# Row-maxima pass: key differences taken the other way round, pairing extended to the diagonal block, and the matching difference tiles in the head-split phase

A Trainium2 kernel in raw Bass, reviewed for correctness before it was run.

## The reference

~~~python
import numpy as np
import jax
import jax.numpy as jnp
def _softmax(x, axis=-1):
    return jax.nn.softmax(x, axis=axis)
def _gelu(x):
    return jax.nn.gelu(x, approximate=True)
def _silu(x):
    return jax.nn.silu(x)
def _sigmoid(x):
    return jax.nn.sigmoid(x)
def _layernorm(x, axis=-1, eps=1e-05):
    m = jnp.mean(x, axis=axis, keepdims=True)
    v = jnp.var(x, axis=axis, keepdims=True)
    return (x - m) / jnp.sqrt(v + eps)
def _scatter_add(tgt, idx, src, axis=0):
    return tgt.at[idx].add(src)
def _segment_sum(src, seg, n):
    return jax.ops.segment_sum(src, seg, n)
kernel_name = 'mk_adj_ffn_d2_adj_r2_7f5fae'
def setup_inputs(seed: int=0):
    np.random.seed(seed)
    _w = jnp.asarray
    def _rec_inputs():
        import jax
        import jax.numpy as jnp
        _gk = jax.random.key(seed)
        x = -0.0005207 + 1.001 * jax.random.normal(jax.random.fold_in(_gk, 1), (4096, 128), jnp.float32)
        _w = (1.0 + jnp.arange(4096, dtype=jnp.float32)) ** (-0.5)
        _w = _w / _w.mean()
        _pij = jnp.clip(0.00195312 * _w[:, None] * _w[None, :], 0.0, 1.0)
        _a = jax.random.uniform(jax.random.fold_in(_gk, 2), (4096, 4096)) < _pij
        _a = jnp.logical_or(_a, jnp.swapaxes(_a, -1, -2))
        _a = jnp.logical_or(_a, jnp.eye(4096, dtype=bool))
        _af = _a.astype(jnp.float32)
        _af = _af * jax.random.uniform(jax.random.fold_in(_gk, 3), (4096, 4096), jnp.float32, 0.05, 2.05)
        adj = _af
        return (x, adj)
    x, adj = _rec_inputs()
    def _L0_gnn_setup():
        import jax, jax.numpy as jnp
        import numpy as np
        N = 4096
        D = 128
        CUTOFF = 1.0
        MU = 1.0
        SIGMA = 0.5
        def sensitivity(r, mu, sigma):
            return jnp.exp(-(1.0 / r - 1.0 / mu) ** 2 / (2.0 * sigma * sigma))
        key = jax.random.key(seed)
        k_z, k_d, k_w = jax.random.split(key, 3)
        z = jax.random.normal(k_z, (N, D), dtype=jnp.float32)
        dist_matrix = jax.random.uniform(k_d, (N, N), dtype=jnp.float32) * 2.0 + 0.05
        W = jax.random.normal(k_w, (D, D), dtype=jnp.float32)
        B = jnp.zeros((D,), dtype=jnp.float32)
        return {'z': z, 'dist_matrix': dist_matrix, 'W': W, 'B': B}
    _L0_gnn_all = _L0_gnn_setup()
    _L0_gnn_in = {k: v for k, v in _L0_gnn_all.items() if k in ('W', 'B')}
    del _L0_gnn_all
    def _L0_ffn_setup():
        import jax, jax.numpy as jnp
        import numpy as np
        B, T, D, H, L = (16, 2048, 128, 128, 2)
        def _lstm(x, W_ih, W_hh, b_ih, b_hh):
            x_proj = jnp.einsum('btd,gd->btg', x, W_ih) + b_ih + b_hh
            h0 = jnp.zeros((x.shape[0], W_hh.shape[1]), x.dtype)
            c0 = jnp.zeros_like(h0)
            def step(carry, xp):
                h, c = carry
                gates = xp + h @ W_hh.T
                i, f, g, o = jnp.split(gates, 4, axis=-1)
                c = jax.nn.sigmoid(f) * c + jax.nn.sigmoid(i) * jnp.tanh(g)
                h = jax.nn.sigmoid(o) * jnp.tanh(c)
                return ((h, c), h)
            _, hs = jax.lax.scan(step, (h0, c0), jnp.swapaxes(x_proj, 0, 1))
            return jnp.swapaxes(hs, 0, 1)
        key = jax.random.key(seed)
        ks = jax.random.split(key, 9)
        s = 1.0 / np.sqrt(H)
        u = lambda k, shape: jax.random.uniform(k, shape, jnp.float32, -s, s)
        return {'x': jax.random.normal(ks[0], (B, T, D), jnp.float32), 'W_ih': u(ks[1], (4 * H, D)), 'W_hh': u(ks[2], (4 * H, H)), 'b_ih': u(ks[3], (4 * H,)), 'b_hh': u(ks[4], (4 * H,)), 'W_lin': u(ks[5], (L, H)), 'b_lin': u(ks[6], (L,)), 'fw_att': jnp.full((1, H), 0.001, jnp.float32), 'bw_att': jnp.full((1, H), 0.001, jnp.float32)}
    _L0_ffn_all = _L0_ffn_setup()
    _L0_ffn_in = {k: v for k, v in _L0_ffn_all.items() if k in ('W_ih', 'W_hh', 'b_ih', 'b_hh', 'W_lin', 'b_lin', 'fw_att', 'bw_att')}
    del _L0_ffn_all
    def _L1_gnn_setup():
        import jax, jax.numpy as jnp
        import numpy as np
        N, F, OUT = (4096, 128, 128)
        key = jax.random.key(seed)
        k1, k2, k3, k4 = jax.random.split(key, 4)
        features = jax.random.normal(k1, (N, F), dtype=jnp.float32)
        adj = jax.random.uniform(k2, (N, N), dtype=jnp.float32)
        gain = float(np.sqrt(2.0))
        b_n = gain * np.sqrt(6.0 / (F + F))
        neigh_W = jax.random.uniform(k3, (F, F), dtype=jnp.float32, minval=-b_n, maxval=b_n)
        b_l = gain * np.sqrt(6.0 / (2 * F + OUT))
        lin_W = jax.random.uniform(k4, (OUT, 2 * F), dtype=jnp.float32, minval=-b_l, maxval=b_l)
        return {'features': features, 'adj': adj, 'neigh_W': neigh_W, 'lin_W': lin_W}
    _L1_gnn_all = _L1_gnn_setup()
    _L1_gnn_in = {k: v for k, v in _L1_gnn_all.items() if k in ('neigh_W', 'lin_W')}
    del _L1_gnn_all
    def _L1_ffn_setup():
        import jax, jax.numpy as jnp
        import numpy as np
        B, T, C = (64, 192, 128)
        NH, NKV = (4, 2)
        HD = C // NH
        NREP = NH // NKV
        NE, TOPK = (8, 2)
        HID = int(8 / 3 * C)
        EPS_RMS = 1e-06
        def _rope_tables(t_len):
            inv_freq = 1.0 / 10000.0 ** (np.arange(0, HD, 2, dtype=np.float32) / HD)
            t = np.arange(t_len, dtype=np.float32)
            freqs = np.outer(t, inv_freq)
            emb = np.concatenate([freqs, freqs], axis=-1)
            return (jnp.asarray(np.cos(emb)), jnp.asarray(np.sin(emb)))
        def _rotate_half(x):
            h = x.shape[-1] // 2
            return jnp.concatenate([-x[..., h:], x[..., :h]], axis=-1)
        def _rmsnorm(v, w):
            return v * jax.lax.rsqrt(jnp.mean(v * v, axis=-1, keepdims=True) + EPS_RMS) * w
        key = jax.random.key(seed)
        ks = jax.random.split(key, 10)
        s = lambda k, shape: jax.random.normal(k, shape, jnp.float32) * 0.02
        return {'x': jax.random.normal(ks[0], (B, T, C), jnp.float32), 'ln1_w': jnp.ones((C,), jnp.float32), 'ln2_w': jnp.ones((C,), jnp.float32), 'wq': s(ks[1], (NH * HD, C)), 'wk': s(ks[2], (NKV * HD, C)), 'wv': s(ks[3], (NKV * HD, C)), 'wo': s(ks[4], (C, C)), 'router_w': s(ks[5], (NE, C)), 'w1': s(ks[6], (NE, HID, C)), 'w2': s(ks[7], (NE, C, HID)), 'w3': s(ks[8], (NE, HID, C))}
    _L1_ffn_all = _L1_ffn_setup()
    _L1_ffn_in = {k: v for k, v in _L1_ffn_all.items() if k in ('ln1_w', 'ln2_w', 'wq', 'wk', 'wv', 'wo', 'router_w', 'w1', 'w2', 'w3')}
    del _L1_ffn_all
    return {'x': x, 'adj': adj, 'L0_gnn_W': _L0_gnn_in['W'], 'L0_gnn_B': _L0_gnn_in['B'], 'L0_ffn_W_ih': _L0_ffn_in['W_ih'], 'L0_ffn_W_hh': _L0_ffn_in['W_hh'], 'L0_ffn_b_ih': _L0_ffn_in['b_ih'], 'L0_ffn_b_hh': _L0_ffn_in['b_hh'], 'L0_ffn_W_lin': _L0_ffn_in['W_lin'], 'L0_ffn_b_lin': _L0_ffn_in['b_lin'], 'L0_ffn_fw_att': _L0_ffn_in['fw_att'], 'L0_ffn_bw_att': _L0_ffn_in['bw_att'], 'L1_gnn_neigh_W': _L1_gnn_in['neigh_W'], 'L1_gnn_lin_W': _L1_gnn_in['lin_W'], 'L1_ffn_ln1_w': _L1_ffn_in['ln1_w'], 'L1_ffn_ln2_w': _L1_ffn_in['ln2_w'], 'L1_ffn_wq': _L1_ffn_in['wq'], 'L1_ffn_wk': _L1_ffn_in['wk'], 'L1_ffn_wv': _L1_ffn_in['wv'], 'L1_ffn_wo': _L1_ffn_in['wo'], 'L1_ffn_router_w': _L1_ffn_in['router_w'], 'L1_ffn_w1': _L1_ffn_in['w1'], 'L1_ffn_w2': _L1_ffn_in['w2'], 'L1_ffn_w3': _L1_ffn_in['w3']}
def reference(x, adj, L0_gnn_W, L0_gnn_B, L0_ffn_W_ih, L0_ffn_W_hh, L0_ffn_b_ih, L0_ffn_b_hh, L0_ffn_W_lin, L0_ffn_b_lin, L0_ffn_fw_att, L0_ffn_bw_att, L1_gnn_neigh_W, L1_gnn_lin_W, L1_ffn_ln1_w, L1_ffn_ln2_w, L1_ffn_wq, L1_ffn_wk, L1_ffn_wv, L1_ffn_wo, L1_ffn_router_w, L1_ffn_w1, L1_ffn_w2, L1_ffn_w3):
    import jax
    import jax.numpy as jnp
    def _L0_gnn_ref(z, dist_matrix, W, B):
        import jax, jax.numpy as jnp
        import numpy as np
        N = 4096
        D = 128
        CUTOFF = 1.0
        MU = 1.0
        SIGMA = 0.5
        def sensitivity(r, mu, sigma):
            return jnp.exp(-(1.0 / r - 1.0 / mu) ** 2 / (2.0 * sigma * sigma))
        msg = z @ W + B
        sens = sensitivity(dist_matrix, MU, SIGMA)
        weights = jnp.where(dist_matrix < CUTOFF, sens, 0.0)
        return weights @ msg
    def _L0_ffn_ref(x, W_ih, W_hh, b_ih, b_hh, W_lin, b_lin, fw_att, bw_att):
        import jax, jax.numpy as jnp
        import numpy as np
        B, T, D, H, L = (16, 2048, 128, 128, 2)
        def _lstm(x, W_ih, W_hh, b_ih, b_hh):
            x_proj = jnp.einsum('btd,gd->btg', x, W_ih) + b_ih + b_hh
            h0 = jnp.zeros((x.shape[0], W_hh.shape[1]), x.dtype)
            c0 = jnp.zeros_like(h0)
            def step(carry, xp):
                h, c = carry
                gates = xp + h @ W_hh.T
                i, f, g, o = jnp.split(gates, 4, axis=-1)
                c = jax.nn.sigmoid(f) * c + jax.nn.sigmoid(i) * jnp.tanh(g)
                h = jax.nn.sigmoid(o) * jnp.tanh(c)
                return ((h, c), h)
            _, hs = jax.lax.scan(step, (h0, c0), jnp.swapaxes(x_proj, 0, 1))
            return jnp.swapaxes(hs, 0, 1)
        lstm_out = _lstm(x, W_ih, W_hh, b_ih, b_hh)
        logits = jnp.einsum('bth,lh->btl', lstm_out, W_lin) + b_lin
        g = jax.lax.stop_gradient(jnp.argmax(logits, axis=-1).astype(lstm_out.dtype))[..., None]
        w = g * lstm_out
        inc = jnp.cumsum(w, axis=1)
        prefix = inc - w
        suffix = inc[:, -1:, :] - inc
        return 2.0 * lstm_out + prefix * fw_att + suffix * bw_att
    def _L1_gnn_ref(features, adj, neigh_W, lin_W):
        import jax, jax.numpy as jnp
        import numpy as np
        N, F, OUT = (4096, 128, 128)
        h = features @ neigh_W.T
        deg = adj.sum(axis=1, keepdims=True) + 1.0
        h = adj @ h / deg
        z = jnp.concatenate([features, h], axis=-1) @ lin_W.T
        return z
    def _L1_ffn_ref(x, ln1_w, ln2_w, wq, wk, wv, wo, router_w, w1, w2, w3):
        import jax, jax.numpy as jnp
        import numpy as np
        B, T, C = (64, 192, 128)
        NH, NKV = (4, 2)
        HD = C // NH
        NREP = NH // NKV
        NE, TOPK = (8, 2)
        HID = int(8 / 3 * C)
        EPS_RMS = 1e-06
        def _rope_tables(t_len):
            inv_freq = 1.0 / 10000.0 ** (np.arange(0, HD, 2, dtype=np.float32) / HD)
            t = np.arange(t_len, dtype=np.float32)
            freqs = np.outer(t, inv_freq)
            emb = np.concatenate([freqs, freqs], axis=-1)
            return (jnp.asarray(np.cos(emb)), jnp.asarray(np.sin(emb)))
        def _rotate_half(x):
            h = x.shape[-1] // 2
            return jnp.concatenate([-x[..., h:], x[..., :h]], axis=-1)
        def _rmsnorm(v, w):
            return v * jax.lax.rsqrt(jnp.mean(v * v, axis=-1, keepdims=True) + EPS_RMS) * w
        Bx, Tx, Cx = x.shape
        h = _rmsnorm(x, ln1_w)
        q = (h @ wq.T).reshape(Bx, Tx, NH, HD).transpose(0, 2, 1, 3)
        k = (h @ wk.T).reshape(Bx, Tx, NKV, HD).transpose(0, 2, 1, 3)
        v = (h @ wv.T).reshape(Bx, Tx, NKV, HD).transpose(0, 2, 1, 3)
        cos, sin = _rope_tables(Tx)
        cos, sin = (cos[None, None], sin[None, None])
        q = q * cos + _rotate_half(q) * sin
        k = k * cos + _rotate_half(k) * sin
        k = jnp.repeat(k, NREP, axis=1)
        v = jnp.repeat(v, NREP, axis=1)
        scores = jnp.einsum('bhtd,bhsd->bhts', q, k) / jnp.sqrt(jnp.float32(HD))
        causal = jnp.tril(jnp.ones((Tx, Tx), dtype=bool))
        scores = jnp.where(causal[None, None], scores, jnp.float32(-1e+30))
        att = jax.nn.softmax(scores, axis=-1)
        y = jnp.einsum('bhts,bhsd->bhtd', att, v).transpose(0, 2, 1, 3).reshape(Bx, Tx, Cx)
        x = x + y @ wo.T
        flat = _rmsnorm(x, ln2_w).reshape(-1, Cx)
        probs = jax.nn.softmax(flat @ router_w.T, axis=-1)
        tp, ti = jax.lax.top_k(probs, TOPK)
        tp = tp / (jnp.sum(tp, axis=-1, keepdims=True) + 1e-09)
        weights = jnp.sum(tp[..., None] * jax.nn.one_hot(ti, NE, dtype=flat.dtype), axis=1)
        out = jnp.zeros_like(flat)
        for e in range(NE):
            hh = jax.nn.silu(flat @ w1[e].T) * (flat @ w3[e].T)
            out = out + weights[:, e:e + 1] * (hh @ w2[e].T)
        return x + out.reshape(Bx, Tx, Cx)
    x = x + _L0_gnn_ref(_layernorm(x, axis=-1), adj, L0_gnn_W, L0_gnn_B)
    x = x + _L0_ffn_ref(_layernorm(x, axis=-1)[None], L0_ffn_W_ih, L0_ffn_W_hh, L0_ffn_b_ih, L0_ffn_b_hh, L0_ffn_W_lin, L0_ffn_b_lin, L0_ffn_fw_att, L0_ffn_bw_att)[0]
    x = x + _L1_gnn_ref(_layernorm(x, axis=-1), adj, L1_gnn_neigh_W, L1_gnn_lin_W)
    x = x + _L1_ffn_ref(_layernorm(x, axis=-1)[None], L1_ffn_ln1_w, L1_ffn_ln2_w, L1_ffn_wq, L1_ffn_wk, L1_ffn_wv, L1_ffn_wo, L1_ffn_router_w, L1_ffn_w1, L1_ffn_w2, L1_ffn_w3)[0]
    return x
_drawn_inputs = setup_inputs
def setup_inputs(seed=0):
    import zlib
    import numpy as np
    out = dict(_drawn_inputs(seed))
    spreads = {'L0_gnn_B': (0.0, 0.323),
     'L0_ffn_fw_att': (0.0010000000474974513, 0.6),
     'L0_ffn_bw_att': (0.0010000000474974513, 0.6),
     'L1_ffn_ln1_w': (1.0, 0.6),
     'L1_ffn_ln2_w': (1.0, 0.6)}
    factors = {'L0_ffn_W_ih': 3.372,
     'L0_ffn_W_hh': 8.0,
     'L0_ffn_b_ih': 8.0,
     'L0_ffn_b_hh': 8.0,
     'L0_ffn_W_lin': 8.0,
     'L0_ffn_b_lin': 8.0,
     'L1_ffn_wq': 8.0,
     'L1_ffn_wk': 8.0,
     'L1_ffn_wv': 8.0,
     'L1_ffn_wo': 8.0,
     'L1_ffn_router_w': 8.0,
     'L1_ffn_w1': 8.0,
     'L1_ffn_w2': 8.0,
     'L1_ffn_w3': 8.0}
    for name, (base, spread) in spreads.items():
        noise = np.random.default_rng([zlib.crc32(name.encode()), seed]).standard_normal(out[name].shape)
        drawn = base * np.exp(spread * noise) if base else spread * noise
        out[name] = jnp.asarray(drawn.astype(out[name].dtype))
    for name, factor in factors.items():
        out[name] = (out[name] * factor).astype(out[name].dtype)
    return out
~~~

## The kernel before

This version passed the check below.

Parts that the change does not touch are left out, as marked.

~~~python
import concourse.bass as bass
from concourse import mybir
from contextlib import ExitStack
import numpy as np
F32 = mybir.dt.float32
BF16 = mybir.dt.bfloat16
F16 = mybir.dt.float16
I32 = mybir.dt.int32
ACT = mybir.ActivationFunctionType
ALU = mybir.AluOpType
AX = mybir.AxisListType
RMAX = bass.bass_isa.ReduceOp.max
P = 128
N = 4096
NT = N // P
G = 512
NG = N // G
TPG = G // P
NHEAD, NKV, HD = 4, 2, 32
NE, HID = 8, 341
TINY = 1e-12
ROUTE_SCALE = 2.0 ** 12
VW = 3 * HD + 1
HCH = [(0, 128), (128, 128), (256, HID - 256)]
# ... lines 25 to 35 left out
class Phase:
# ... lines 37 to 44 left out
    def sb(self, name, shape, dt=F32):
        return self.stack.enter_context(self.nc.sbuf_tensor(f"{self.name}_{name}", shape, dt))
    def ps(self, name, shape, dt=F32):
        return self.stack.enter_context(self.nc.psum_tensor(f"{self.name}_{name}", shape, dt))
    def sem(self, name):
        s = self.nc.alloc_semaphore(f"{self.name}_{name}")
# ... lines 51 to 86 left out
def normalise(nc, name, T, src, dst, dst_t, rms_weight=None, eps=1e-5, tiles=NT, load=None):
    with Phase(nc, name) as ph:
# ... lines 89 to 105 left out
        def _(dve):
# ... lines 107 to 128 left out
            for t in range(tiles):
                if rms_weight is None:
                    nc.vector.tensor_scalar(dst[:, t, :], src[:, t, :], mv[:, t, 0:1], inv[:, t:t + 1],
                                            ALU.subtract, ALU.mult).then_inc(rows_ready, 1)
                else:
                    nc.vector.scalar_tensor_tensor(out=dst[:, t, :], in0=src[:, t, :], scalar=inv[:, t:t + 1],
# ... lines 135 to 152 left out
def normalise_twice(nc, T):
    with Phase(nc, "norm3") as ph:
# ... lines 155 to 168 left out
        def _(dve):
# ... lines 170 to 190 left out
            def rows(t):
                nc.vector.tensor_scalar(T.xn[:, t, :], T.x[:, t, :], mv[:, t, 0:1], inv[0][:, t:t + 1],
                                        ALU.subtract, ALU.mult).then_inc(rows_ready, 1)
            for t in range(TPG):
                rows(t)
# ... lines 196 to 221 left out
        def _(pool):
            nc.gpsimd.memset(T.ident16[:, :], 0.0).then_inc(zeroed, 1)
            nc.gpsimd.memset(T.future_keys[:, :, :], 0.0).then_inc(zeroed, 1)
            nc.gpsimd.memset(T.past_queries[:, :, :], 0.0).then_inc(zeroed, 1)
            pool.wait_ge(zeroed, 3)
# ... lines 227 to 259 left out
LEAD = 4
# ... lines 261 to 263 left out
def neighbour_product(nc, T):
    SB = 4
    NP = NT // SB
    NR = 4
# ... lines 268 to 337 left out
QUAD = 4
PERIOD = 16
PIECE = 52
NPIECE = 10
LAG = 13 * PERIOD
GATES = [0, 1, 2, 3]
FIRST_GUESS = float(0x5F3759DF)
def lstm(nc, T):
    NQ = NT * NT // QUAD
    QPT = NT // QUAD
    NRING = 4
    NH = 4
    HALF = G // 2
    with Phase(nc, "lstm") as ph:
# ... lines 352 to 408 left out
        def _(pe):
# ... lines 410 to 432 left out
            def beside(v):
                q, r = quad_at(v, 2), v % PERIOD
                if q is not None and r < QUAD:
                    t = q // QPT
                    pe.wait_ge(wt_ready, QUAD * q + r + 1)
                    first = q % QPT == 0 and r == 0
                    if first and t >= 1:
                        pe.wait_ge(x_added, t)
                    nc.tensor.matmul(acc[:, :], wt[:, q % 2, r, :], T.msg[:, (q % QPT) * QUAD + r, :],
# ... lines 442 to 448 left out
                t, i = divmod(v - LAG + 12, P)
                if 0 <= t < NT and i < 8:
                    if i == 0:
                        pe.wait_ge(xt_ready, t + 1)
# ... lines 453 to 461 left out
        def _(act):
# ... lines 463 to 486 left out
            def beside(v):
                r = v % PERIOD
                q = quad_at(v, -1)
                if q is not None and r in (1, 2):
                    shift(q, r - 1)
                q = quad_at(v, 0)
                if q is not None and r in (6, 11):
                    h = 0 if r == 6 else 1
                    c = slice(h * HALF, (h + 1) * HALF)
# ... lines 496 to 498 left out
                    nc.scalar.activation(sens[:, q % 2, c], rec[:, q % 2, c], ACT.Square,
                                         bias=-1.0).then_inc(sq_ready, 1)
                if q is not None and r in (7, 12):
                    h = 0 if r == 7 else 1
                    c = slice(h * HALF, (h + 1) * HALF)
# ... lines 504 to 516 left out
        def _(dve):
# ... lines 518 to 539 left out
            s.done(nc.vector.tensor_copy(wrec[:, 0, :, :], wtmp[:, :, :]))
            s.done(nc.vector.tensor_tensor(wrec[:, 1, :, :], wtmp[:, :, :], wrec[:, 0, :, :], ALU.subtract))
            s.done(nc.vector.memset(h_parts[:, :, :], -1.0))
            s.mark(nc.vector.memset(one_less[:, 0:1], -1.0))
# ... lines 544 to 548 left out
            def step(n):
# ... lines 550 to 556 left out
                nc.vector.tensor_tensor_scan(out=h[:, 0:3:2], data0=tanh_pair[:, :], data1=one_less[:, :], initial=1.0,
                                             op0=ALU.mult, op1=ALU.subtract).then_inc(high_ready, 1)
                dve.wait_ge(high_ready, n + 2)
                nc.vector.tensor_tensor_scan(out=h[:, 3:5], data0=tanh_pair[:, :], data1=h[:, 1:3], initial=1.0,
                                             op0=ALU.mult, op1=ALU.subtract).then_inc(low_ready, 1)
                nc.vector.tensor_scalar(T.hid_t[:, n:n + 1], tanh_o, 1.0, tanh_c, ALU.add, ALU.mult).then_inc(full_ready, 1)
                dve.wait_ge(c_ready, n + 1)
                nc.vector.tensor_scalar(tanhs[:, 3:4], c_twice, 0.5, None, ALU.mult).then_inc(c_kept, 1)
            def beside(v):
                r = v % PERIOD
                q = quad_at(v, 0)
                if q is not None and r < NPIECE:
                    c = slice(r * PIECE, min((r + 1) * PIECE, G)) if r != NPIECE - 1 else slice(r * PIECE, G)
                    dve.wait_ge(dist_ready, 2 * q + 1 if c.stop <= HALF else 2 * q + 2)
                    if r == 0 and q >= 2:
                        dve.wait_ge(sq_ready, 2 * (q - 1))
                    nc.vector.reciprocal(rec[:, q % 2, c], dist[:, q % 3, c]).then_inc(rec_ready, 1)
                q = quad_at(v, 1)
                if q is not None and NPIECE <= r < NPIECE + QUAD:
                    j = r - NPIECE
                    c = slice(j * P, (j + 1) * P)
# ... lines 578 to 614 left out
                if t is not None:
                    dve.wait_ge(inv_ready, t + 1)
                    if t >= 1:
                        dve.wait_ge(transposed, t)
                    nc.vector.tensor_scalar(row[:, :], T.x[:, t, :], mv[:, 0:1], inv[1][:, :], ALU.subtract,
                                            ALU.mult).then_inc(row_ready, 1)
            for v in range(LAG + N):
# ... lines 622 to 642 left out
def add_sequence_sums(nc, T):
    with Phase(nc, "sums") as ph:
# ... lines 645 to 692 left out
        def _(dve):
# ... lines 694 to 699 left out
            s.sync()
            s.mark(nc.vector.tensor_tensor(cols[:, 2:3], cols[:, 0:1], cols[:, 1:2], ALU.subtract))
            nc.vector.tensor_scalar(cols[:, 3:4], cols[:, 0:1], -1.0, None, ALU.mult).then_inc(ready, 1)
            for g in range(NG):
# ... lines 704 to 762 left out
def split_heads(nc, T):
    NQ, NK = NHEAD * HD, NKV * HD
    with Phase(nc, "heads") as ph:
# ... lines 766 to 775 left out
        sin = [ph.sb(f"sin{i}", [P, G]) for i in range(2)]
        q, qs = ([ph.sb(f"{n}{i}", [P, G]) for i in range(2)] for n in ("q", "qs"))
        k, ks = ([ph.sb(f"{n}{i}", [P, G]) for i in range(m)] for n, m in (("k", 3), ("ks", 2)))
        d = ph.sb("d", [P, G])
        d_high, d_low = ph.sb("d_high", [P, G], F16), ph.sb("d_low", [P, G], F16)
        d_ready, d_high_ready, d_low_ready, d_placed = (ph.sem(n) for n in ("d_ready", "d_high_ready", "d_low_ready", "d_placed"))
        q_high, q_low = ([ph.sb(f"{n}{i}", [P, G], F16) for i in range(2)] for n in ("q_high", "q_low"))
        k_high, k_low = ([ph.sb(f"{n}{i}", [P, G], F16) for i in range(2)] for n in ("k_high", "k_low"))
# ... lines 784 to 800 left out
            return slice(i * HD, (i + 1) * HD)
        @block.sync
        def _(sp):
            sp.dma_start(raw[:, :], T.D["wqk"]).then_inc(w_loaded, 16)
            sp.dma_start(ln[:, :], T.D["ln1"].broadcast_to([P, P])).then_inc(ln_loaded, 16)
            sp.dma_start(wv[:, :], T.D["wv"]).then_inc(wv_loaded, 16)
            def load_tables(g):
                if g >= 2:
                    sp.wait_ge(q_turned_by, g - 1)
                    sp.wait_ge(k_turned_by, g - 1)
                sp.dma_start(cos[g % 2][:, :], T.D["cos"][:, g * G:(g + 1) * G]).then_inc(tables[g % 2], 16)
                sp.dma_start(sin[g % 2][:, :], T.D["sin"][:, g * G:(g + 1) * G]).then_inc(tables[g % 2], 16)
            def place(g):
                c = slice(g * G, (g + 1) * G)
                sp.wait_ge(q_high_ready, g + 1)
                for h in range(NHEAD):
                    for i in (0, 2):
                        sp.dma_start(T.qs[h][rows(i), c], q_high[g % 2][rows(h), :]).then_inc(q_high_placed[g % 2], 16)
            def place_difference(p):
                c = slice(p * G, (p + 1) * G)
                sp.wait_ge(d_low_ready, p + 1)
                for h in range(NKV):
                    sp.dma_start(T.kd[h][0:2 * HD, c], d_high[2 * h * HD:2 * (h + 1) * HD, :]).then_inc(d_placed, 16)
                    sp.dma_start(T.kd[h][rows(2), c], d_low[rows(2 * h), :]).then_inc(d_placed, 16)
            load_tables(0)
            load_tables(1)
            for g in range(NG):
                if g + 2 < NG:
                    load_tables(g + 2)
                place(g)
                if g % 2 == 0 and 1 <= g // 2 <= NPAIR:
                    place_difference(g // 2 - 1)
            sp.wait_ge(d_placed, 16 * 2 * NKV * NPAIR)
            for i in range(2):
                sp.wait_ge(q_high_placed[i], 16 * 2 * NHEAD * (NG // 2))
                sp.wait_ge(q_low_placed[i], 16 * NHEAD * (NG // 2))
                sp.wait_ge(k_high_placed[i], 16 * NKV * (NG // 2))
                sp.wait_ge(k_low_placed[i], 16 * NKV * (NG // 2))
        @block.tensor
        def _(pe):
            pe.wait_ge(wv_loaded, 16)
            pe.wait_ge(weights_ready, 2)
            for g in range(NG):
                x = T.xn_t[:, g * G:(g + 1) * G]
                if g >= 2:
                    pe.wait_ge(q_turned_by, g - 1)
                nc.tensor.matmul(q_plain[g % 2][:, :], wqk[:, 0:NQ], x, start=True, stop=True)
                nc.tensor.matmul(q_turned[g % 2][:, :], wqk[:, NQ:2 * NQ], x, start=True, stop=True).then_inc(q_projected, 1)
                if g >= 2:
                    pe.wait_ge(v_stored, g - 1)
                for t in range(TPG):
                    last = nc.tensor.matmul(vp[g % 2][:, t, :], T.xn_t[:, (TPG * g + t) * P:(TPG * g + t + 1) * P],
                                            wv[:, :], start=True, stop=True)
                last.then_inc(v_ready, 1)
                if g >= 1:
                    pe.wait_ge(k_turned_by, g)
                nc.tensor.matmul(k_plain[:, :], wqk[:, 2 * NQ:2 * NQ + 2 * NK], x, start=True, stop=True)
                nc.tensor.matmul(k_turned[:, :], wqk[:, 2 * NQ + 2 * NK:], x, start=True, stop=True).then_inc(k_projected, 1)
        @block.vector
        def _(dve):
            s = Steps(dve, chain)
            dve.wait_ge(w_loaded, 16)
            nc.vector.tensor_reduce(largest[:, 0:1], raw[:, 0:NQ], AX.X, ALU.max, apply_absolute_value=True)
# ... lines 864 to 885 left out
            def turn(g):
# ... lines 887 to 890 left out
                    dve.wait_ge(q_low_ready, g - 1)
                    dve.wait_ge(q_high_ready, g - 1)
                    dve.wait_ge(q_ready, g - 1)
                nc.vector.tensor_tensor(q[b][:, :], q_plain[b][:, :], cos[b][:, :], ALU.mult)
                nc.vector.tensor_tensor(qs[b][:, :], q_turned[b][:, :], sin[b][:, :], ALU.mult).then_inc(q_turned_by, 1)
                dve.wait_ge(k_projected, g + 1)
                if g >= 2:
                    dve.wait_ge(k_ready, g - 1)
                if g >= 3:
                    dve.wait_ge(k_low_ready, g - 2)
                    dve.wait_ge(k_high_ready, g - 2)
                    dve.wait_ge(d_ready, min((g - 1) // 2, NPAIR))
                nc.vector.tensor_tensor(k[g % 3][:, :], k_plain[:, :], cos[b][:, :], ALU.mult)
                nc.vector.tensor_tensor(ks[b][:, :], k_turned[:, :], sin[b][:, :], ALU.mult).then_inc(k_turned_by, 1)
            def lows(g):
                b = g % 2
                dve.wait_ge(v_ready, g + 1)
                nc.vector.tensor_copy(T.v[:, TPG * g:TPG * (g + 1), :, :],
                                      vp[b][:, :, :].rearrange("p t (k d) -> p t k d", k=NKV)).then_inc(v_stored, 1)
                if g >= 2:
                    dve.wait_ge(q_low_placed[b], 16 * NHEAD * (g // 2))
                    dve.wait_ge(k_low_placed[b], 16 * NKV * (g // 2))
                dve.wait_ge(q_high_ready, g + 1)
                nc.vector.tensor_tensor(q_low[b][:, :], q[b][:, :], q_high[b][:, :], ALU.subtract).then_inc(q_low_ready, 1)
                dve.wait_ge(k_high_ready, g + 1)
                nc.vector.tensor_tensor(k_low[b][:, :], k[g % 3][:, :], k_high[b][:, :], ALU.subtract).then_inc(k_low_ready, 1)
                p = g // 2
                if b and p < NPAIR:
                    if p >= 1:
                        dve.wait_ge(d_placed, 16 * 2 * NKV * p)
                    nc.vector.tensor_tensor(d[:, :], k[(g - 1) % 3][:, :], k[g % 3][:, :], ALU.subtract).then_inc(d_ready, 1)
                    dve.wait_ge(d_ready, p + 1)
                    nc.vector.tensor_copy(d_high[:, :], d[:, :]).then_inc(d_high_ready, 1)
                    dve.wait_ge(d_high_ready, p + 1)
                    nc.vector.tensor_tensor(d_low[:, :], d[:, :], d_high[:, :], ALU.subtract).then_inc(d_low_ready, 1)
            for g in range(NG):
                turn(g)
                if g >= 1:
                    lows(g - 1)
            lows(NG - 1)
        @block.gpsimd
        def _(pool):
            for h in range(NKV):
                nc.gpsimd.memset(T.ks[h][3 * HD:3 * HD + 2, :], MAX_UNIT).then_inc(ks_ready, 1)
            pool.wait_ge(ks_ready, NKV)
            pool.wait_ge(largest_ready, 1)
            nc.gpsimd.partition_all_reduce(largest_of_all[:, :], largest[:, :], P, RMAX).then_inc(all_ready, 1)
            nc.gpsimd.memset(T.v_parts[:, :, :, VW - 1:VW], 1.0).then_inc(ones_ready, 1)
            def place_low(g):
                c = slice(g * G, (g + 1) * G)
                pool.wait_ge(k_low_ready, g + 1)
                for h in range(NKV):
                    pool.dma_start(T.ks[h][rows(2), c], k_low[g % 2][rows(2 * h), :]).then_inc(k_low_placed[g % 2], 16)
            for g in range(NG):
                b = g % 2
                pool.wait_ge(q_turned_by, g + 1)
                nc.gpsimd.tensor_tensor(q[b][:, :], q[b][:, :], qs[b][:, :], ALU.add).then_inc(q_ready, 1)
                pool.wait_ge(k_turned_by, g + 1)
                nc.gpsimd.tensor_tensor(k[g % 3][:, :], k[g % 3][:, :], ks[b][:, :], ALU.add).then_inc(k_ready, 1)
                if g >= 1:
                    place_low(g - 1)
            place_low(NG - 1)
        @block.scalar
        def _(act):
            def place_low(g):
                c = slice(g * G, (g + 1) * G)
                act.wait_ge(q_low_ready, g + 1)
                for h in range(NHEAD):
                    act.dma_start(T.qs[h][rows(1), c], q_low[g % 2][rows(h), :]).then_inc(q_low_placed[g % 2], 16)
            for g in range(NG):
                b = g % 2
                c = slice(g * G, (g + 1) * G)
                if g >= 2:
                    act.wait_ge(q_high_placed[b], 16 * 2 * NHEAD * (g // 2))
                    act.wait_ge(k_high_placed[b], 16 * NKV * (g // 2))
                act.wait_ge(q_ready, g + 1)
                nc.scalar.copy(q_high[b][:, :], q[b][:, :]).then_inc(q_high_ready, 1)
                act.wait_ge(k_ready, g + 1)
                nc.scalar.copy(k_high[b][:, :], k[g % 3][:, :]).then_inc(k_high_ready, 1)
                act.wait_ge(k_high_ready, g + 1)
                for h in range(NKV):
                    act.dma_start(T.ks[h][0:2 * HD, c], k_high[b][2 * h * HD:2 * (h + 1) * HD, :]).then_inc(k_high_placed[b], 16)
                if g >= 1:
                    place_low(g - 1)
            place_low(NG - 1)
MAX_UNIT = 2.0 ** 15
NPAIR = (NG - 1) // 2
LOWEST = -3e38
def row_maxima(nc, T):
    K = 3 * HD
    with Phase(nc, "maxima") as ph:
        sc = [ph.ps(f"sc{i}", [P, 2, G]) for i in range(3)]
        flat = ph.ps("flat", [2, NHEAD, G], F16)
        more = [ph.sb(f"more{i}", [P, G]) for i in range(3)]
        more_ready = ph.sem("more_ready")
        part = ph.sb("part", [P, 2, NHEAD, NG // 2])
        neg = ph.sb("neg", [P, 2, NHEAD])
        halves = [ph.sb(f"halves{i}", [P, TPG, NHEAD, 2], F16) for i in range(2)]
        scored, reduced, neg_ready = ph.sem("scored"), ph.sem("reduced"), ph.sem("neg_ready")
        high_ready, halves_ready = ph.sem("high_ready"), ph.sem("halves_ready")
        flat_ready, placed, split = ph.sem("flat_ready"), ph.sem("placed"), ph.sem("split")
        block = ph.block()
        units = [(g, k, h, c) for g in range(NG) for k in range(TPG) for h in range(NHEAD) for c in range(g // 2 + 1)]
        doubled = [2 * c + 1 < g for g, k, h, c in units]
        tiles_done = [sum(NHEAD * (g // 2 + 1) * TPG for g in range(t // TPG)) + NHEAD * (t // TPG // 2 + 1) * (t % TPG + 1)
                      for t in range(NT)]
        @block.tensor
        def _(pe):
            def flatten(g):
                pe.wait_ge(halves_ready, TPG * (g + 1))
                if g >= 1:
                    pe.wait_ge(placed, g)
                for h in range(NHEAD):
                    for k in range(TPG):
                        last = nc.tensor.transpose(flat[:, h, k * P:(k + 1) * P], halves[g % 2][:, k, h, :],
                                                   T.ident16[:, :])
                last.then_inc(flat_ready, 1)
            for u, (g, k, h, c) in enumerate(units):
                if (k, h, c) == (1, 0, 0) and g >= 1:
                    flatten(g - 1)
                if u >= 3:
                    pe.wait_ge(reduced, u - 2)
                t = g * TPG + k
                if doubled[u]:
                    nc.tensor.matmul(sc[u % 3][:, 0, :], T.qs[h][0:K, t * P:(t + 1) * P], T.kd[h // 2][0:K, c * G:(c + 1) * G],
                                     start=True, stop=True)
                    nc.tensor.matmul(sc[u % 3][:, 1, :], T.qs[h][0:K, t * P:(t + 1) * P],
                                     T.ks[h // 2][0:K, (2 * c + 1) * G:(2 * c + 2) * G],
                                     start=True, stop=True).then_inc(scored, 1)
                    continue
                for j in range(min(2, g + 1 - 2 * c)):
                    s = 2 * c + j
                    o = sc[u % 3][:, j, :]
                    last = nc.tensor.matmul(o, T.qs[h][0:K, t * P:(t + 1) * P], T.ks[h // 2][0:K, s * G:(s + 1) * G],
                                            start=True, stop=(s != g))
                    if s == g:
                        last = nc.tensor.matmul(o, T.ident16[:, :], T.future_keys[:, k, :], start=False, stop=True)
                last.then_inc(scored, 1)
            flatten(NG - 1)
        @block.vector
        def _(dve):
            for u, (g, k, h, c) in enumerate(units):
                w = min(2, g + 1 - 2 * c)
                t = g * TPG + k
                if h == 0 and c == 0 and t >= 2:
                    dve.wait_ge(neg_ready, t - 1)
                if doubled[u]:
                    dve.wait_ge(more_ready, sum(doubled[:u + 1]))
                dve.wait_ge(scored, u + 1)
                if doubled[u]:
                    m = more[(sum(doubled[:u + 1]) - 1) % 3][:, :]
                    nc.vector.tensor_tensor_reduce(out=m, in0=m, in1=sc[u % 3][:, 1, :], scale=1.0, scalar=LOWEST, op0=ALU.add, op1=ALU.max,
                                                   accum_out=part[:, k % 2, h, c:c + 1]).then_inc(reduced, 1)
                else:
                    nc.vector.reduce_max(part[:, k % 2, h, c:c + 1], sc[u % 3][:, 0:w, :].rearrange("p a s -> p (a s)"),
                                         AX.X).then_inc(reduced, 1)
                if h == NHEAD - 1 and c == g // 2:
                    dve.wait_ge(reduced, tiles_done[t])
                    if t >= 2:
                        dve.wait_ge(halves_ready, t - 1)
                    nc.vector.tensor_reduce(neg[:, k % 2, :], part[:, k % 2, :, 0:g // 2 + 1], AX.X, ALU.max,
                                            negate=True).then_inc(neg_ready, 1)
                    dve.wait_ge(neg_ready, t + 1)
                    if g >= 2:
                        dve.wait_ge(flat_ready, g - 1)
                    nc.vector.tensor_scalar(halves[g % 2][:, k, :, 0], neg[:, k % 2, :], 1 / MAX_UNIT, None,
                                            ALU.mult).then_inc(high_ready, 1)
                    dve.wait_ge(high_ready, t + 1)
                    nc.vector.scalar_tensor_tensor(out=halves[g % 2][:, k, :, 1], in0=neg[:, k % 2, :],
                                                   scalar=1 / MAX_UNIT, in1=halves[g % 2][:, k, :, 0],
                                                   op0=ALU.mult, op1=ALU.subtract).then_inc(halves_ready, 1)
        @block.gpsimd
        def _(pool):
# ... lines 1064 to 1066 left out
            s.done(nc.gpsimd.tensor_copy(part(0), T.v[:, :, :, :]))
            s.done(nc.gpsimd.tensor_tensor(T.v[:, :, :, :], T.v[:, :, :, :], part(0), ALU.subtract))
            s.done(nc.gpsimd.tensor_copy(part(1), T.v[:, :, :, :]))
            s.done(nc.gpsimd.tensor_tensor(part(2), T.v[:, :, :, :], part(1), ALU.subtract))
        @block.scalar
        def _(act):
            def place(g):
                act.wait_ge(flat_ready, g + 1)
                for h in range(NHEAD):
                    last = nc.scalar.copy(T.qs[h][3 * HD:3 * HD + 2, g * G:(g + 1) * G], flat[:, h, :])
                last.then_inc(placed, 1)
            pairs = [u for u in range(len(units)) if doubled[u]]
            place(0)
            for n, u in enumerate(pairs):
                g, k, h, c = units[u]
                if (k, h, c) == (2, 0, 0):
                    place(g - 1)
                act.wait_ge(scored, u + 1)
                if n >= 3:
                    act.wait_ge(reduced, pairs[n - 3] + 1)
                nc.scalar.activation(more[n % 3][:, :], sc[u % 3][:, 0, :], ACT.Relu).then_inc(more_ready, 1)
            place(NG - 1)
def attend(nc, T):
    PROB_SHIFT = 8.0
    K = 3 * HD + 2
    NB = 4
    BEHIND = 4
    with Phase(nc, "attend") as ph:
        sc = [ph.ps(f"sc{i}", [P, 2, G]) for i in range(2)]
        banks = [ph.ps(f"heads{h}", [P, G]) for h in range(NHEAD)]
        heads = [bank[0:VW, :] for bank in banks]
# ... lines 1098 to 1109 left out
        block = ph.block()
        units = [(g, 2 * pair, h) for g in range(NG) for kv in range(NKV) for pair in range(2 * (g + 1))
                 for h in (2 * kv, 2 * kv + 1)]
        first_of = [units.index((g, 0, 2 * kv)) for g in range(NG) for kv in range(NKV)] + [len(units)]
        NSPAN = NKV * NG
        ROUND = 2
        def queries(u):
            g, tile, h = units[u]
            return slice(2 * P if tile == TPG * g + 2 else 0, G)
        def after(u, n):
# ... lines 1120 to 1136 left out
        def _(pe):
            def score(u):
                g, tile, h = units[u]
                c = queries(u)
                if u >= 2:
                    pe.wait_ge(exps_ready, u - 1)
                for k in range(2):
                    o = sc[u % 2][:, k, c]
                    last = nc.tensor.matmul(o, T.ks[h // 2][0:K, (tile + k) * P:(tile + k + 1) * P],
                                            T.qs[h][0:K, g * G + c.start:(g + 1) * G],
                                            start=True, stop=(tile < TPG * g))
                    if tile >= TPG * g:
                        last = nc.tensor.matmul(o, T.ident16[:, :], T.past_queries[:, tile - TPG * g + k, c],
                                                start=False, stop=True)
                last.then_inc(scored, 1)
            def multiply(u):
                g, tile, h = units[u]
                c = queries(u)
                if u in first_of and g >= 1:
                    pe.wait_ge(added, TPG * (first_of.index(u) - 1))
                pe.wait_ge(low_ready, u + 1)
                for k in range(2):
                    values = T.v_parts[:, tile + k, h // 2, :]
                    for part in (high, low):
                        last = nc.tensor.matmul(heads[h][:, c], values, part[u % NB][:, k, c],
                                                start=(tile == 0 and k == 0 and part is high),
                                                stop=True, skip_group_check=True)
                last.then_inc(multiplied, 1)
# ... lines 1165 to 1177 left out
            pe.wait_ge(wo_one, 1)
            for u in range(len(units)):
                due = round_at(u, BEHIND + 1, 4)
                if due is not None:
                    project(*due)
                score(u)
                if u >= BEHIND:
                    multiply(u - BEHIND)
            for u in range(len(units) - BEHIND, len(units)):
                multiply(u)
            for i in range(ROUND):
                project(NSPAN - 1, i)
        @block.scalar
        def _(act):
            unit = act.alloc_register("score_unit")
            act.reg_load(unit, T.score_unit[0:1, 0:1].bitcast(I32))
            def heads_away(span):
# ... lines 1195 to 1198 left out
                for h in (2 * kv, 2 * kv + 1):
                    nc.scalar.copy(ot[:, h, :], heads[h][0:VW, :]).then_inc(heads_out, 1)
            for u in range(len(units)):
                c = queries(u)
                act.wait_ge(scored, u + 1)
                if u >= NB:
                    act.wait_ge(low_ready, u - NB + 1)
                exp = nc.scalar.activation(exp32[u % NB][:, :, c], sc[u % 2][:, :, c], ACT.Exp, bias=PROB_SHIFT,
                                           scale=unit)
                if u % 2:
                    if u >= NB:
                        act.wait_ge(multiplied, u - NB + 1)
                    exp = nc.scalar.activation(high[u % NB][:, :, c], sc[u % 2][:, :, c], ACT.Exp, bias=PROB_SHIFT,
                                               scale=unit)
                exp.then_inc(exps_ready, 1)
# ... lines 1214 to 1223 left out
        def _(dve):
            def add_round(span, i):
                g, kv = divmod(span, NKV)
                for b in range(TPG // ROUND):
# ... lines 1228 to 1240 left out
                    nc.vector.scalar_tensor_tensor(out=T.xn[:, t, :], in0=both[:, 1, 0:P], scalar=inv[:, n % 2, 1:2],
                                                   in1=T.xn[:, t, :], op0=ALU.mult, op1=ALU.add).then_inc(added, 1)
            for u in range(len(units)):
                c = queries(u)
                dve.wait_ge(exps_ready, u + 1)
# ... lines 1246 to 1250 left out
                nc.vector.tensor_tensor(low[u % NB][:, :, c], exp32[u % NB][:, :, c], high[u % NB][:, :, c],
                                        ALU.subtract).then_inc(low_ready, 1)
                due = round_at(u, 3, 3)
                if due is not None:
# ... lines 1255 to 1257 left out
def route(nc, T):
    with Phase(nc, "route") as ph:
# ... lines 1260 to 1310 left out
        def _(dve):
# ... lines 1312 to 1354 left out
            nc.vector.scalar_tensor_tensor(out=parts[:, :, 1, :], in0=hot[:, 0, :, :], scalar=ROUTE_SCALE,
                                           in1=high16[:, :, :], op0=ALU.mult, op1=ALU.subtract).then_inc(weights_ready, 1)
def experts(nc, T, out):
    NC = len(HCH)
    FIRST_AND_OTHERS = (slice(0, 1), slice(1, NE))
    with Phase(nc, "experts") as ph:
# ... lines 1361 to 1391 left out
        def _(pe):
# ... lines 1393 to 1425 left out
            with pe.Fori(0, NG // 2) as gg:
                for b in range(2):
                    g = gg * 2 + b
                    for e in range(NE):
                        ups(g, b, e)
                        if b == 1 and e == 0:
                            turn_back(g - 1)
                        if e >= 1:
# ... lines 1434 to 1465 left out
        def _(dve):
# ... lines 1467 to 1479 left out
            def low_of_f(g, b):
                dve.wait_ge(f_high, LEAD + g + 1)
                nc.vector.scalar_tensor_tensor(out=f[b][:, 1, :], in0=T.xn_t[:, bass.ds(g * G, G)], scalar=scale[:, 0:1],
                                               in1=f[b][:, 0, :], op0=ALU.mult, op1=ALU.subtract).then_inc(f_low, 1)
            def add_group(g):
                o = T.x[:, bass.ds(g * TPG, TPG), :].rearrange("p t c -> p (t c)")
# ... lines 1486 to 1491 left out
            for n, which in enumerate(FIRST_AND_OTHERS):
                for j, w in enumerate((T.w1, T.w3)):
                    dve.wait_ge(w_high, 2 * n + j + 1)
                    nc.vector.scalar_tensor_tensor(out=w13[:, j, 1, which, :], in0=w[:, which, :], scalar=scale[:, 1:2],
                                                   in1=w13[:, j, 0, which, :], op0=ALU.mult,
                                                   op1=ALU.subtract).then_inc(w_low, 1)
            with dve.Fori(0, NG // 2) as gg:
                for b in range(2):
# ... lines 1500 to 1549 left out
def program(nc, D, out):
    T = Tensors()
    Phase.used.clear()
    with ExitStack() as ctx:
        def sb(name, shape, dt=F32):
            return ctx.enter_context(nc.sbuf_tensor(name, shape, dt))
# ... lines 1556 to 1562 left out
        with ExitStack() as first:
            ctx_first = first.enter_context
            T.gnn_w = ctx_first(nc.sbuf_tensor("gnn_w", [P, P], F32))
            T.gnn_b = ctx_first(nc.sbuf_tensor("gnn_b", [P, P], F32))
            T.wih = ctx_first(nc.sbuf_tensor("wih", [P, 4 * P], F32))
            T.whh = ctx_first(nc.sbuf_tensor("whh", [P, 4 * P], F32))
            T.bias_rows = ctx_first(nc.sbuf_tensor("bias_rows", [P, 2, 4 * P], F32))
            T.msg = ctx_first(nc.sbuf_tensor("msg", [P, NT, P], F32))
# ... lines 1571 to 1573 left out
            T.hid_t = ctx_first(nc.sbuf_tensor("hid_t", [P, N], F32))
            lstm(nc, T)
            add_sequence_sums(nc, T)
        with ExitStack() as second:
            def sb2(name, shape, dt=F32):
                return second.enter_context(nc.sbuf_tensor(name, shape, dt))
# ... lines 1580 to 1588 left out
        with ExitStack() as third:
            def sb3(name, shape, dt=F32):
                return third.enter_context(nc.sbuf_tensor(name, shape, dt))
# ... lines 1592 to 1594 left out
            with ExitStack() as fourth:
                T.h1 = fourth.enter_context(nc.sbuf_tensor("h1", [P, NT, P], F32))
                T.ln_w = fourth.enter_context(nc.sbuf_tensor("ln_w", [P, P], F32))
# ... lines 1598 to 1603 left out
            with ExitStack() as till_attend:
                T.v = till_attend.enter_context(nc.sbuf_tensor("v", [P, NT, NKV, HD], F32))
# ... lines 1606 to 1608 left out
        with ExitStack() as fifth:
            T.route_t = fifth.enter_context(nc.sbuf_tensor("route_t", [P, N], F16))
            T.w1, T.w3 = (fifth.enter_context(nc.sbuf_tensor(n, [P, NE, HID], F32)) for n in ("w1", "w3"))
            T.w2 = fifth.enter_context(nc.sbuf_tensor("w2", [P, NE, len(HCH), P], F32))
            T.largest = fifth.enter_context(nc.sbuf_tensor("largest", [P, 3], F32))
            with ExitStack() as sixth:
                T.h2 = sixth.enter_context(nc.sbuf_tensor("h2", [P, NT, P], F32))
                T.ln_w = sixth.enter_context(nc.sbuf_tensor("ln_w2", [P, P], F32))
# ... lines 1617 to 1620 left out
def rope_tables():
# ... lines 1622 to 1626 left out
    return np.tile(cos, (P // HD, 1)), np.tile(sin * sign, (P // HD, 1))
# ... lines 1628 to 1650 left out
def kernel(**inputs):
# ... lines 1652 to 1655 left out
    D = {k: nc.dram_tensor(f"in_{k}", v.shape, mybir.dt.from_np(v.dtype), kind="ExternalInput").ap()
         for k, v in arrays.items()}
    out = nc.dram_tensor("out", [N, P], F32, kind="ExternalOutput").ap()
# ... lines 1659 to 1662 left out
~~~

## The change

The row-maximum pass takes the maximum of two key blocks as relu of their score difference plus one block's score, so the vector engine reads one PSUM bank per pair instead of two. The change subtracts the even block from the odd one, so the causal mask can be added to the difference: a masked key then gives relu 0 and leaves the even block's score. The pair that holds the diagonal of an odd group can therefore be doubled too, and only the lone diagonal block of an even group is reduced directly. `NPAIR` grows from 3 to 4, with one more difference tile computed and placed after the loop.

~~~diff
--- before.py
+++ after.py
@@ -827,10 +827,11 @@
             for g in range(NG):
                 if g + 2 < NG:
                     load_tables(g + 2)
                 place(g)
-                if g % 2 == 0 and 1 <= g // 2 <= NPAIR:
+                if g % 2 == 0 and g >= 2:
                     place_difference(g // 2 - 1)
+            place_difference(NPAIR - 1)
             sp.wait_ge(d_placed, 16 * 2 * NKV * NPAIR)
             for i in range(2):
                 sp.wait_ge(q_high_placed[i], 16 * 2 * NHEAD * (NG // 2))
                 sp.wait_ge(q_low_placed[i], 16 * NHEAD * (NG // 2))
@@ -917,9 +918,9 @@
                 p = g // 2
                 if b and p < NPAIR:
                     if p >= 1:
                         dve.wait_ge(d_placed, 16 * 2 * NKV * p)
-                    nc.vector.tensor_tensor(d[:, :], k[(g - 1) % 3][:, :], k[g % 3][:, :], ALU.subtract).then_inc(d_ready, 1)
+                    nc.vector.tensor_tensor(d[:, :], k[g % 3][:, :], k[(g - 1) % 3][:, :], ALU.subtract).then_inc(d_ready, 1)
                     dve.wait_ge(d_ready, p + 1)
                     nc.vector.tensor_copy(d_high[:, :], d[:, :]).then_inc(d_high_ready, 1)
                     dve.wait_ge(d_high_ready, p + 1)
                     nc.vector.tensor_tensor(d_low[:, :], d[:, :], d_high[:, :], ALU.subtract).then_inc(d_low_ready, 1)
@@ -973,9 +974,9 @@
                 if g >= 1:
                     place_low(g - 1)
             place_low(NG - 1)
 MAX_UNIT = 2.0 ** 15
-NPAIR = (NG - 1) // 2
+NPAIR = NG // 2
 LOWEST = -3e38
 def row_maxima(nc, T):
     K = 3 * HD
     with Phase(nc, "maxima") as ph:
@@ -990,9 +991,9 @@
         high_ready, halves_ready = ph.sem("high_ready"), ph.sem("halves_ready")
         flat_ready, placed, split = ph.sem("flat_ready"), ph.sem("placed"), ph.sem("split")
         block = ph.block()
         units = [(g, k, h, c) for g in range(NG) for k in range(TPG) for h in range(NHEAD) for c in range(g // 2 + 1)]
-        doubled = [2 * c + 1 < g for g, k, h, c in units]
+        doubled = [2 * c + 1 <= g for g, k, h, c in units]
         tiles_done = [sum(NHEAD * (g // 2 + 1) * TPG for g in range(t // TPG)) + NHEAD * (t // TPG // 2 + 1) * (t % TPG + 1)
                       for t in range(NT)]
         @block.tensor
         def _(pe):
@@ -1012,20 +1013,18 @@
                     pe.wait_ge(reduced, u - 2)
                 t = g * TPG + k
                 if doubled[u]:
                     nc.tensor.matmul(sc[u % 3][:, 0, :], T.qs[h][0:K, t * P:(t + 1) * P], T.kd[h // 2][0:K, c * G:(c + 1) * G],
-                                     start=True, stop=True)
+                                     start=True, stop=(2 * c + 1 != g))
+                    if 2 * c + 1 == g:
+                        nc.tensor.matmul(sc[u % 3][:, 0, :], T.ident16[:, :], T.future_keys[:, k, :], start=False, stop=True)
                     nc.tensor.matmul(sc[u % 3][:, 1, :], T.qs[h][0:K, t * P:(t + 1) * P],
-                                     T.ks[h // 2][0:K, (2 * c + 1) * G:(2 * c + 2) * G],
+                                     T.ks[h // 2][0:K, 2 * c * G:(2 * c + 1) * G],
                                      start=True, stop=True).then_inc(scored, 1)
                     continue
-                for j in range(min(2, g + 1 - 2 * c)):
-                    s = 2 * c + j
-                    o = sc[u % 3][:, j, :]
-                    last = nc.tensor.matmul(o, T.qs[h][0:K, t * P:(t + 1) * P], T.ks[h // 2][0:K, s * G:(s + 1) * G],
-                                            start=True, stop=(s != g))
-                    if s == g:
-                        last = nc.tensor.matmul(o, T.ident16[:, :], T.future_keys[:, k, :], start=False, stop=True)
+                nc.tensor.matmul(sc[u % 3][:, 0, :], T.qs[h][0:K, t * P:(t + 1) * P], T.ks[h // 2][0:K, g * G:(g + 1) * G],
+                                 start=True, stop=False)
+                last = nc.tensor.matmul(sc[u % 3][:, 0, :], T.ident16[:, :], T.future_keys[:, k, :], start=False, stop=True)
                 last.then_inc(scored, 1)
             flatten(NG - 1)
         @block.vector
         def _(dve):
~~~

## The check

The check is the build for the chip, then a run in the instruction-level simulator with its race detector on. The run must end, and the outputs must be finite and agree with the reference within bounds. The ways it can end:

A. it passes
B. a data race: two accesses to the same memory (SBUF, PSUM or DRAM) that nothing orders, a PSUM bank conflict among them
C. a semaphore race: a wait that different increments can meet, or an increment or clear that is not ordered with a wait and can change what the wait sees
D. deadlock or hang: instructions wait on each other for ever, whether the build finds the cycle, the simulator stops, or the run times out
E. NaN or inf turns up in an output or on the way
F. wrong values: finite, but they differ from the reference by more than the check allows
G. a read of memory that was never written or still holds another tile's data, or an access out of bounds
H. the build refuses the kernel: no space, an operand or instruction that the hardware rules do not allow, or a check of the builder such as low-precision accumulation
I. the chip stops the program with an error

## The review, before the run

**Head split, difference tiles.** `NG` is 8, so `NPAIR = NG // 2` gives 4 pairs, made in `lows(1)`, `lows(3)`, `lows(5)` and `lows(7)`. SP places p = 0, 1, 2 at g = 2, 4, 6 and p = 3 after the loop. Each placement is 4 DMAs, or 64 counts. `lows(7)` waits for 192, which p = 0 to 2 supply, and the final wait is 256, which all four supply. The fourth placement waits for `d_low_ready` 4, which `lows(7)` gives without needing anything later from SP. No cycle here.

**Ring of three k tiles.** `turn(g)` waits for `d_ready` at `min((g - 1) // 2, NPAIR)`. At g = 7 that is 3, exactly the differences issued up to `lows(5)`. Swapping the operands changes no lifetime. `d`, `d_high` and `d_low` are reused only after `d_placed`. Safe.

**Algebra and mask.** The difference is now odd minus even, and bank 1 takes `2 * c * G:(2 * c + 1) * G`, the even block. With mask M the result is max(s_even, s_odd − M), the same value a directly masked score would give. The mask requirement is therefore no stricter than before. The magnitude of `d` is unchanged, so fp16 range is no worse.

**Undoubled units.** Only 2c = g remains. There w = 1 and DVE reads `sc[u % 3][:, 0:w, :]`, which is bank 0 alone. No unwritten PSUM is read.

**Accumulation.** Bank 0 opens with `start=True`, and the mask matmul continues it with `start=False`. Bank 1 is its own group in another bank. `scored` is incremented on the last matmul. Safe.

**`T.kd` space.** The allocation is not shown. If it follows `NPAIR * G`, it grows by 1 KiB per head in each partition. If the size is fixed at three groups, the build would refuse the slice. This is a small remaining risk.

**ACT order in `row_maxima`: the least trusted place.** This block is unchanged, but the contents of `pairs` are not. Formerly the first doubled unit was in g = 2. With `2 * c + 1 <= g`, all 16 units of g = 1 are doubled. g = 0 has 4·4·1 = 16 units, so g = 1, k = 0 is u = 16 to 19, and (k, h, c) = (1, 0, 0) of g = 1 is u = 20.

- ACT runs `place(0)` before any relu. It begins with `act.wait_ge(flat_ready, g + 1)`, so it needs `flat_ready` 1.
- PE alone increments `flat_ready`, in `flatten(0)`, at `if (k, h, c) == (1, 0, 0) and g >= 1`, which is u = 20.
- Before that, at u = 19, PE executes `pe.wait_ge(reduced, u - 2)`, so it needs `reduced` 17, which means unit 16 must be reduced.
- DVE at u = 16 executes `dve.wait_ge(more_ready, sum(doubled[:u + 1]))`, so it needs `more_ready` 1.
- ACT gives `more_ready` only in the pair loop, after `place(0)`.

PE waits for DVE, DVE waits for ACT, and ACT waits for PE. `reduced` stays at 16, `more_ready` at 0 and `flat_ready` at 0. The three `sc` buffers let PE run only to u = 18, two units short of `flatten(0)`. The Trainium skill ("Trainium Architecture — The Big Picture") says that each engine has its own instruction stream and meets the others only through semaphores, so nothing can break the cycle. In the old version u = 16 to 19 needed no ACT work, and PE reached u = 20.

**A second fault behind it.** With g = 1 in `pairs`, `(k, h, c) == (2, 0, 0)` calls `place(0)` again. `placed` would then run one ahead, and `flatten(2)`, which waits for 2, could be released by the duplicate rather than by `place(1)`. The run does not get that far.

Nothing earlier than u = 19 looks able to fail first, apart from the unseen allocation.

Chances: A 3%, B 1%, C 1%, D 89%, E 0.5%, F 1%, G 1%, H 3%, I 0.5%.

Forecast: D

## The result

The version deadlocked.

~~~text
DeadlockException: Deadlock detected!
simulate(): machine quiescent with 47 timeline(s) still parked — deadlock:
  core 0 I-150526: parked on DeviceAcquire { device: Engine { engine: PE, component: WAIT_STAGE }, role: OTHER, parts: DeviceParts { mask: 65535, mode: 0 } }
  core 0 I-150526: parked on SemWait { wait: SyncWait { sync_type: semaphore, id: 147, ant_name: Some("maxima_reduced"), wait_mode: sem_ge_imm, wait_value: Some(17), wait_reg: None }, receive_overhead_ns: 29 }
  core 0 I-150527: parked on DeviceAcquire { device: Engine { engine: PE, component: WAIT_STAGE }, role: OTHER, parts: DeviceParts { mask: 65535, mode: 0 } }
  core 0 I-150528: parked on DeviceAcquire { device: Engine { engine: PE, component: WAIT_STAGE }, role: OTHER, parts: DeviceParts { mask: 65535, mode: 0 } }
  core 0 I-150530: parked on DeviceAcquire { device: Engine { engine: PE, component: WAIT_STAGE }, role: OTHER, parts: DeviceParts { mask: 65535, mode: 0 } }
  core 0 I-150531: parked on DeviceAcquire { device: Engine { engine: PE, component: WAIT_STAGE }, role: OTHER, parts: DeviceParts { mask: 65535, mode: 0 } }
  core 0 I-150532: parked on DeviceAcquire { device: Engine { engine: PE, component: WAIT_STAGE }, role: OTHER, parts: DeviceParts { mask: 65535, mode: 0 } }
  core 0 I-150533: parked on DeviceAcquire { device: Engine { engine: PE, component: WAIT_STAGE }, role: OTHER, parts: DeviceParts { mask: 65535, mode: 0 } }
  core 0 I-150534: parked on DeviceAcquire { device: Engine { engine: PE, component: WAIT_STAGE }, role: OTHER, parts: DeviceParts { mask: 65535, mode: 0 } }
  core 0 I-150543: parked on DeviceAcquire { device: Engine { engine: PE, component: WAIT_STAGE }, role: OTHER, parts: DeviceParts { mask: 65535, mod
~~~

## The repair

A later version passed the same check. Against the failing version:

~~~diff
--- before.py
+++ after.py
@@ -1069,19 +1069,18 @@
             s.done(nc.gpsimd.tensor_tensor(part(2), T.v[:, :, :, :], part(1), ALU.subtract))
         @block.scalar
         def _(act):
             def place(g):
                 act.wait_ge(flat_ready, g + 1)
                 for h in range(NHEAD):
                     last = nc.scalar.copy(T.qs[h][3 * HD:3 * HD + 2, g * G:(g + 1) * G], flat[:, h, :])
                 last.then_inc(placed, 1)
             pairs = [u for u in range(len(units)) if doubled[u]]
-            place(0)
             for n, u in enumerate(pairs):
                 g, k, h, c = units[u]
                 if (k, h, c) == (2, 0, 0):
                     place(g - 1)
                 act.wait_ge(scored, u + 1)
                 if n >= 3:
                     act.wait_ge(reduced, pairs[n - 3] + 1)
                 nc.scalar.activation(more[n % 3][:, :], sc[u % 3][:, 0, :], ACT.Relu).then_inc(more_ready, 1)
             place(NG - 1)
~~~

## Why

**The three streams in code order.** In `row_maxima`, ACT runs `place(0)` before its pair loop. That call starts with `act.wait_ge(flat_ready, g + 1)`, so ACT waits for `flat_ready` 1 before it computes any relu. Only after that does the loop issue the activations that increment `more_ready`.

PE walks the units in order. `flatten(0)`, the only source of `flat_ready` 1, runs at `if (k, h, c) == (1, 0, 0) and g >= 1`. Before each unit's matmuls PE executes `pe.wait_ge(reduced, u - 2)`.

DVE walks the same units. For a doubled unit it executes `dve.wait_ge(more_ready, sum(doubled[:u + 1]))` before the instruction that increments `reduced`.

**The count.** g = 0 has 4 tiles × 4 heads × 1 pair = 16 units, u = 0 to 15, none doubled. g = 1, k = 0 is u = 16 to 19, and `flatten(0)` comes at u = 20.

The change to `doubled = [2 * c + 1 <= g for g, k, h, c in units]` makes u = 16 the first doubled unit. DVE stops there, waiting for `more_ready` 1, with `reduced` at 16. PE passes u = 18, which needs 16, and stops at u = 19, which needs 17. That is the `maxima_reduced` wait with `wait_value: Some(17)` in the message.

So PE at u = 19 waits for DVE, DVE at u = 16 waits for ACT, and ACT in `place(0)` waits for PE at u = 20. None can move.

In the version before, the test was `2 * c + 1 < g`, so no unit of g = 1 needed ACT. PE reached u = 20 with undoubled units only, and the early `place(0)` was harmless.

**The repair.** It deletes the single line `place(0)` before the loop. ACT now computes the relus of u = 16 to 23 first. At u = 24, which is (2, 0, 0) of g = 1, the loop's `place(g - 1)` calls `place(0)`.

PE reaches `flatten(0)` at u = 20 once it has passed the wait of u = 19 for `reduced` 17, which unit 16 supplies with the help of ACT; the wait for 18 comes after `flatten(0)`. `flatten(0)` there also needs `halves_ready` 4, which the four tiles of g = 0 give. `flat_ready` 1 therefore does not depend on anything after u = 24 on ACT.

This is a cure: the cycle is gone because the wait moved behind the work it blocked. No place is lost either. The loop calls `place(0)` to `place(6)` for g = 1 to 7, and `place(NG - 1)` makes eight.

The deletion also removes a duplicate. With g = 1 in `pairs`, the failing version would have called `place(0)` twice and pushed `placed` one ahead, so the wait in `flatten(2)` could have been met without `place(1)`. The `reduced` and `more_ready` waits on the way there would still have put PE after relus that ACT issues behind `place(1)`. No run shows either, since the program stopped first.

**Lines with no part in it.** The swapped subtraction, the even key block in bank 1, the mask matmul in bank 0, the larger `NPAIR` and the extra `place_difference(NPAIR - 1)` all stand unchanged in the passing version.

**Not settled.** The message is cut off, so the parked ACT and DVE waits are not printed; they follow from the code and the PE value. Another possible cure, calling `flatten(0)` before unit 16 on PE and dropping the duplicate in the loop, is not run.

## On a chip

The same hang would be expected on a chip, because the cycle lies in three engines' program order and their semaphore waits, and no timing can open it. The Trainium skill, "Debugging Trainium Hangs", names unsatisfiable semaphore waits as a cause of kernel hangs, which end in an execution timeout. No chip run is shown.

## The review in hindsight

The review was right in letter, place and mechanism. What decided it was leaving the edited lines to ask which unchanged code reads `doubled`: it noted that `pairs` now begins in g = 1, then counted u = 16 as the first doubled unit, u = 19 as the PE wait and u = 20 as `flatten(0)`.

The predicted wait, "it needs `reduced` 17", is the value in the tool message. The second suspicion, the repeated `place(0)`, is also removed by the repair's single deletion, though no run reached it. The small risk it left open over the size of `T.kd` did not come true: the passing version keeps `NPAIR = NG // 2` with no other change.

## What to carry to other kernels

When a change widens the set of work items that pass through another engine, find every list and guard derived from that set, and look for a prologue on that engine that relied on the first item coming later. Write down the first item's index, the producer's wait just before the signal the prologue needs, and the buffer depth; if the signal lies beyond that depth, the streams lock. A prologue call that a loop guard now also makes should be counted as well, because its semaphore then runs ahead.
